# First full kernel for the two-layer block: Taylor-gated attention stand-in, SiLU FFN, on-chip NF4 quantisation and second FFN, in raw Bass with a static step schedule

A Trainium2 kernel in raw Bass, reviewed for correctness before it was run.

## The reference

~~~python
import numpy as np
import jax
import jax.numpy as jnp
def _softmax(x, axis=-1):
    return jax.nn.softmax(x, axis=axis)
def _gelu(x):
    return jax.nn.gelu(x, approximate=True)
def _silu(x):
    return jax.nn.silu(x)
def _sigmoid(x):
    return jax.nn.sigmoid(x)
def _layernorm(x, axis=-1, eps=1e-05):
    m = jnp.mean(x, axis=axis, keepdims=True)
    v = jnp.var(x, axis=axis, keepdims=True)
    return (x - m) / jnp.sqrt(v + eps)
def _scatter_add(tgt, idx, src, axis=0):
    return tgt.at[idx].add(src)
def _segment_sum(src, seg, n):
    return jax.ops.segment_sum(src, seg, n)
kernel_name = 'mk_seq_postln_d1_jaxref_r8_f57cc1'
def setup_inputs(seed: int=0):
    np.random.seed(seed)
    _w = jnp.asarray
    def _L0_attn_setup():
        import jax, jax.numpy as jnp
        import numpy as np
        B, T, H, S, F, G = (2, 256, 512, 128, 1248, 6)
        GRAD_ORDER_MIN = 4
        THD = 2.5
        key = jax.random.key(seed)
        ks = jax.random.split(key, 9)
        sc = 0.02
        hidden_states = jax.random.normal(ks[0], (B, T, H), jnp.float32)
        up_w = jax.random.normal(ks[1], (S, H), jnp.float32) * sc
        gate_w = jax.random.normal(ks[2], (S, H), jnp.float32) / np.sqrt(H)
        local_point = jax.random.normal(ks[3], (S,), jnp.float32)
        local_approx_output = jax.random.normal(ks[4], (H, S), jnp.float32) * sc
        fuse_weight = jax.random.normal(ks[5], (H, S, G), jnp.float32) * sc
        discount_factor = jnp.asarray(np.cumsum(np.log(np.arange(1, G + 1, dtype=np.float64))), jnp.float32)
        ffn_gate_w = jax.random.normal(ks[6], (F, H), jnp.float32) * sc
        ffn_up_w = jax.random.normal(ks[7], (F, H), jnp.float32) * sc
        ffn_down_w = jax.random.normal(ks[8], (H, F), jnp.float32) * sc
        return {'hidden_states': hidden_states, 'up_w': up_w, 'gate_w': gate_w, 'local_point': local_point, 'local_approx_output': local_approx_output, 'fuse_weight': fuse_weight, 'discount_factor': discount_factor, 'ffn_gate_w': ffn_gate_w, 'ffn_up_w': ffn_up_w, 'ffn_down_w': ffn_down_w}
    _L0_attn_in = _L0_attn_setup()
    def _L0_ffn_setup():
        import jax, jax.numpy as jnp
        import numpy as np
        NF4_CODE = jnp.array([-1.0, -0.6961928009986877, -0.5250730514526367, -0.39491748809814453, -0.28444138169288635, -0.18477343022823334, -0.09105003625154495, 0.0, 0.07958029955625534, 0.16093020141124725, 0.24611230194568634, 0.33791524171829224, 0.44070982933044434, 0.5626170039176941, 0.7229568362236023, 1.0], dtype=jnp.float32)
        BLOCKSIZE = 64
        def nf4_quant_dequant(w):
            shape = w.shape
            flat = w.reshape(-1, BLOCKSIZE)
            absmax = jnp.max(jnp.abs(flat), axis=1, keepdims=True)
            normalized = flat / jnp.where(absmax == 0, 1.0, absmax)
            bounds = (NF4_CODE[:-1] + NF4_CODE[1:]) * 0.5
            idx = jnp.searchsorted(bounds, normalized)
            return (NF4_CODE[idx] * absmax).reshape(shape)
        key = jax.random.key(seed)
        k1, k2, k3, kx = jax.random.split(key, 4)
        D, H = (512, 1376)
        scale = 0.02
        w1 = jax.random.normal(k1, (H, D), jnp.float32) * scale
        w2 = jax.random.normal(k2, (H, D), jnp.float32) * scale
        w3 = jax.random.normal(k3, (D, H), jnp.float32) * scale
        x = jax.random.normal(kx, (2, 256, D), jnp.float32)
        return {'x': x, 'w1': w1, 'w2': w2, 'w3': w3}
    _L0_ffn_in = _L0_ffn_setup()
    _d = {'L0_attn_hidden_states': _L0_attn_in['hidden_states'], 'L0_attn_up_w': _L0_attn_in['up_w'], 'L0_attn_gate_w': _L0_attn_in['gate_w'], 'L0_attn_local_point': _L0_attn_in['local_point'], 'L0_attn_local_approx_output': _L0_attn_in['local_approx_output'], 'L0_attn_fuse_weight': _L0_attn_in['fuse_weight'], 'L0_attn_discount_factor': _L0_attn_in['discount_factor'], 'L0_attn_ffn_gate_w': _L0_attn_in['ffn_gate_w'], 'L0_attn_ffn_up_w': _L0_attn_in['ffn_up_w'], 'L0_attn_ffn_down_w': _L0_attn_in['ffn_down_w'], 'L0_ffn_w1': _L0_ffn_in['w1'], 'L0_ffn_w2': _L0_ffn_in['w2'], 'L0_ffn_w3': _L0_ffn_in['w3']}
    _x0 = _d['L0_attn_hidden_states']
    _d['L0_attn_hidden_states'] = jax.random.normal(jax.random.fold_in(jax.random.key(seed), 1), (2, 512, 512), dtype=_x0.dtype)
    del _x0
    return _d
def reference(L0_attn_hidden_states, L0_attn_up_w, L0_attn_gate_w, L0_attn_local_point, L0_attn_local_approx_output, L0_attn_fuse_weight, L0_attn_discount_factor, L0_attn_ffn_gate_w, L0_attn_ffn_up_w, L0_attn_ffn_down_w, L0_ffn_w1, L0_ffn_w2, L0_ffn_w3):
    def _L0_attn_ref(hidden_states, up_w, gate_w, local_point, local_approx_output, fuse_weight, discount_factor, ffn_gate_w, ffn_up_w, ffn_down_w):
        import jax, jax.numpy as jnp
        import numpy as np
        B, T, H, S, F, G = (2, 256, 512, 128, 1248, 6)
        GRAD_ORDER_MIN = 4
        THD = 2.5
        approx_up = hidden_states @ up_w.T
        gate_pre = hidden_states @ gate_w.T
        delta = gate_pre - local_point
        neg_factor = jnp.where(delta > 0, 1.0, -1.0).astype(hidden_states.dtype)
        delta_abs = jnp.abs(delta)
        log_delta = jnp.log(delta_abs)
        keep = (delta_abs <= THD).astype(hidden_states.dtype)
        approx_out = approx_up @ local_approx_output.T
        for idx in range(G):
            m = idx + 1
            dterm = jnp.exp(log_delta * m - discount_factor[idx])
            if m % 2 == 1:
                dterm = dterm * neg_factor
            tmp = dterm * approx_up
            if m > GRAD_ORDER_MIN:
                tmp = tmp * keep
            approx_out = approx_out + tmp @ fuse_weight[:, :, idx].T
        ffn_out = jax.nn.silu(hidden_states @ ffn_gate_w.T) * (hidden_states @ ffn_up_w.T) @ ffn_down_w.T
        return approx_out + ffn_out
    def _L0_ffn_ref(x, w1, w2, w3):
        import jax, jax.numpy as jnp
        import numpy as np
        NF4_CODE = jnp.array([-1.0, -0.6961928009986877, -0.5250730514526367, -0.39491748809814453, -0.28444138169288635, -0.18477343022823334, -0.09105003625154495, 0.0, 0.07958029955625534, 0.16093020141124725, 0.24611230194568634, 0.33791524171829224, 0.44070982933044434, 0.5626170039176941, 0.7229568362236023, 1.0], dtype=jnp.float32)
        BLOCKSIZE = 64
        def nf4_quant_dequant(w):
            shape = w.shape
            flat = w.reshape(-1, BLOCKSIZE)
            absmax = jnp.max(jnp.abs(flat), axis=1, keepdims=True)
            normalized = flat / jnp.where(absmax == 0, 1.0, absmax)
            bounds = (NF4_CODE[:-1] + NF4_CODE[1:]) * 0.5
            idx = jnp.searchsorted(bounds, normalized)
            return (NF4_CODE[idx] * absmax).reshape(shape)
        dq1 = nf4_quant_dequant(w1)
        dq2 = nf4_quant_dequant(w2)
        dq3 = nf4_quant_dequant(w3)
        gate = jnp.einsum('bsd,hd->bsh', x, dq1)
        up = jnp.einsum('bsd,hd->bsh', x, dq2)
        h = jax.nn.silu(gate) * up
        return jnp.einsum('bsh,dh->bsd', h, dq3)
    x = L0_attn_hidden_states
    x = _layernorm(x + _L0_attn_ref(x, L0_attn_up_w, L0_attn_gate_w, L0_attn_local_point, L0_attn_local_approx_output, L0_attn_fuse_weight, L0_attn_discount_factor, L0_attn_ffn_gate_w, L0_attn_ffn_up_w, L0_attn_ffn_down_w), axis=-1)
    x = _layernorm(x + _L0_ffn_ref(x, L0_ffn_w1, L0_ffn_w2, L0_ffn_w3), axis=-1)
    return x
_drawn_inputs = setup_inputs
def setup_inputs(seed=0):
    import zlib
    import numpy as np
    out = dict(_drawn_inputs(seed))
    spreads = {}
    factors = {}
    for name, (base, spread) in spreads.items():
        noise = np.random.default_rng([zlib.crc32(name.encode()), seed]).standard_normal(out[name].shape)
        drawn = base * np.exp(spread * noise) if base else spread * noise
        out[name] = jnp.asarray(drawn.astype(out[name].dtype))
    for name, factor in factors.items():
        out[name] = (out[name] * factor).astype(out[name].dtype)
    return out
~~~

## The kernel

A first version; none has passed the check yet.

The kernel computes both post-layernorm layers on one core, with each fp32 product done as three float32r matmuls on high and low parts. NF4 rounding of w1, w2 and w3 is cut into 255 small steps, a ScalarE steep Relu plus a VectorE min-and-add each. `deal()` spreads these steps over the phases of layer 1 and layer 2 so that they fill idle time. GpSimd normalises and rescales the units, and w3 reuses the Q slots of w1/w2 units once TensorE has transposed them. All ordering is by hand-counted semaphores.

~~~python
from contextlib import ExitStack
import numpy as np
import concourse.bass as bass
from concourse import mybir
F32 = mybir.dt.float32
F32R = mybir.dt.float32r
BF16 = mybir.dt.bfloat16
ALU = mybir.AluOpType
ACT = mybir.ActivationFunctionType
AX_X = mybir.AxisListType.X
P = 128
TOK = 1024
D = 512
DC = D // P
HALF = 512
TT = TOK // P
S = 128
G = 6
F1 = 1248
F2 = 1376
C1 = -(-F1 // P)
C2 = -(-F2 // P)
KEEP_FROM = 5
THD = 2.5
EPS = 1e-5
BLOCK = 64
TINY = 1.1754943508222875e-38
CODE = np.array([-1.0, -0.6961928009986877, -0.5250730514526367, -0.39491748809814453, -0.28444138169288635,
                 -0.18477343022823334, -0.09105003625154495, 0.0, 0.07958029955625534, 0.16093020141124725,
                 0.24611230194568634, 0.33791524171829224, 0.44070982933044434, 0.5626170039176941,
                 0.7229568362236023, 1.0], dtype=np.float32)
BOUND = (CODE[:-1] + CODE[1:]) * np.float32(0.5)
NB = len(BOUND)
STEEP = 2.0 ** 60
def code_rises():
    rises = []
    for k in range(NB):
        r = np.float32(CODE[k + 1] - CODE[k])
        near = (r, np.nextafter(r, np.float32(2)), np.nextafter(r, np.float32(0)))
        rises.append(float([x for x in near if np.float32(CODE[k] + x) == CODE[k + 1]][0]))
    return rises
RISE = code_rises()
UW = 1024
PAIR = 2 * F2
W3_UNITS = [(q, a, min(UW, PAIR - a)) for q in range(2) for a in range(0, PAIR, UW)]
UNITS = C2 + len(W3_UNITS)
def unit_shape(u):
    if u < C2:
        return u, min(P, F2 - u * P), UW
    q, a, width = W3_UNITS[u - C2]
    return 3 * q + a // UW, P, width
STEPS = [(u, k) for _, u, k in sorted((NB * u + 1.8 * k, u, k) for u in range(UNITS) for k in range(NB))]
FIRST = {u: STEPS.index((u, 0)) for u in range(UNITS)}
LAST = {u: STEPS.index((u, NB - 1)) for u in range(UNITS)}
PREP = {u: max(0, FIRST[u] - 8) for u in range(UNITS)}
PREPS = {s: [u for u in range(UNITS) if PREP[u] == s] for s in range(len(STEPS))}
TERM_STEPS, PAIR_STEPS, DOWN_STEPS, FFN_STEPS = 3, 4.5, 5, 5
def deal():
    done, plan = 0, {}
    def give(key, upto):
        nonlocal done
        upto = min(len(STEPS), max(done, int(upto)))
        plan[key] = (done, upto)
        done = upto
    for m in range(G + 1):
        give(("term", m), done + TERM_STEPS)
    base = done
    for i in range(2 * C1):
        give(("pair", 1, i), base + PAIR_STEPS * (i + 1))
    for f in range(C1):
        give(("down", 1, f), done + DOWN_STEPS)
    give(("norm", 1), max(done, LAST[0] + 1))
    base = done
    for i in range(2 * C2):
        f = i // 2
        need = LAST[min(f + 1, C2 - 1)] + 1 if i % 2 == 0 else 0
        give(("pair", 2, i), max(base + FFN_STEPS * (i + 1), need))
    give(("w3", 0), LAST[C2 + 2] + 1)
    give(("w3", 1), len(STEPS))
    return plan
PLAN = deal()
JOBS = ([("pre", 0)] + [("fuse", m) for m in range(G + 1)] + [("in", f) for f in range(C1)]
        + [("out", f) for f in range(C1)] + [("nf4in", f) for f in range(C2)] + [("nf4out", f) for f in range(C2)])
JOB = {job: j for j, job in enumerate(JOBS)}
RAW_JOBS = 1 + (G + 1) + 2 * C1
RAW_SLOTS = 5
LHS = {("fuse", m): m for m in range(G + 1)}
LHS.update({("out", f): G + 1 + f for f in range(C1)})
LHS.update({("nf4out", f): G + 1 + C1 + f for f in range(C2)})
def rows(f, width):
    return min(P, width - f * P)
def build(nc, xT, xN, w_pre, w_fuse, w_in, w_out, point, discount, w1, w2, w3, ident_in, out):
    with ExitStack() as ctx:
        def sb(name, shape, dt=F32):
            return ctx.enter_context(nc.sbuf_tensor(name, shape, dt))
        def sem(name):
            return ctx.enter_context(nc.semaphore(name))
        x_hi, x_lo = sb("x_hi", [P, DC, TOK], F32R), sb("x_lo", [P, DC, TOK], F32R)
        R = sb("R", [P, TT, D])
        h = sb("h", [P, C2 * TOK])
        w_hi, w_lo = sb("w_hi", [P, 2, 1024], F32R), sb("w_lo", [P, 2, 1024], F32R)
        l_hi, l_lo = sb("l_hi", [P, 2, TOK], F32R), sb("l_lo", [P, 2, TOK], F32R)
        w3T = sb("w3T", [P, C2 * D])
        Q = sb("Q", [P, C2, UW])
        acc = sb("acc", [P, 2, UW])
        NR = 3
        relu = sb("relu", [P, NR, UW], BF16)
        amax, rcp = sb("amax", [P, UNITS, UW // BLOCK]), sb("rcp", [P, UNITS, UW // BLOCK])
        ident = sb("ident", [P, P])
        point_sb, disc, fact = sb("point_sb", [P, 1]), sb("disc", [P, G]), sb("fact", [P, G])
        stats, mv = sb("stats", [P, TT, 6]), sb("mv", [P, TT, 2])
        std = sb("std", [P, 5, TT])
        PS = ctx.enter_context(nc.psum_tensor("PS", [P, 8, 512], F32))
        xT_raw = h[:, 0:DC * TOK].rearrange("p (c t) -> p c t", c=DC)
        up, delta, ta, tb, kept = (h[:, (DC + i) * TOK:(DC + i + 1) * TOK] for i in range(5))
        term_tile = [up, ta, tb, ta, tb, ta, tb]
        def w_raw(j):
            return w3T[:, (j % RAW_SLOTS) * 1024:(j % RAW_SLOTS) * 1024 + 1024]
        def job_shape(j):
            kind, f = JOBS[j]
            if kind in ("pre",):
                return P, 2 * DC * P
            if kind == "fuse":
                return P, D
            if kind == "in":
                return P, 2 * DC * rows(f, F1)
            if kind == "nf4in":
                return P, 2 * DC * rows(f, F2)
            return rows(f, F1 if kind == "out" else F2), D
        s_point = sem("s_point")
        s_ident = sem("s_ident")
        s_x = [sem(f"s_x{c}") for c in range(DC)]
        s_R = sem("s_R")
        s_raw = [sem(f"s_raw{i}") for i in range(RAW_SLOTS)]
        s_q = [sem(f"s_q{i}") for i in range(C2)]
        s_out = sem("s_out")
        s_fact = sem("s_fact")
        s_xh, s_xl = sem("s_xh"), sem("s_xl")
        s_whi = sem("s_whi")
        s_wlo = sem("s_wlo")
        s_wlo4 = sem("s_wlo4")
        s_lhi = sem("s_lhi")
        s_llo_t = sem("s_llo_t")
        s_llo_h = sem("s_llo_h")
        s_pre = sem("s_pre")
        s_pre_read = sem("s_pre_read")
        s_t = sem("s_t")
        s_keep = sem("s_keep")
        s_pair = sem("s_pair")
        s_silu = sem("s_silu")
        s_h = sem("s_h")
        s_l_used = sem("s_l_used")
        s_tile = sem("s_tile")
        s_y = sem("s_y")
        s_st, s_ln, s_sqrt, s_norm = sem("s_st"), sem("s_ln"), sem("s_sqrt"), sem("s_norm")
        s_xtr = sem("s_xtr")
        s_prep = sem("s_prep")
        s_nrm = sem("s_nrm")
        s_relu = sem("s_relu")
        s_step = sem("s_step")
        s_dq = sem("s_dq")
        s_tr = sem("s_tr")
        s_w3tr = sem("s_w3tr")
        s_w3T = sem("s_w3T")
        block = ctx.enter_context(nc.Block())
        def wait_stage2(eng, n):
            lasts = [G, G + C1, G + C1 + C2]
            if n in lasts:
                eng.wait_ge(s_tile, TT * (lasts.index(n) + 1))
            else:
                eng.wait_ge(s_l_used, n + 1 - sum(1 for x in lasts if x < n))
        def wait_w_slot(eng, j):
            if j < 2:
                return
            kind, f = JOBS[j - 2]
            if kind == "pre":
                eng.wait_ge(s_pre, 1)
            elif kind in ("in", "nf4in"):
                eng.wait_ge(s_pair, 2 * (f + 1) + (2 * C1 if kind == "nf4in" else 0))
            else:
                wait_stage2(eng, LHS[JOBS[j - 2]])
        def lo_jobs_raw(j):
            return sum(1 for kind, _ in JOBS[:j + 1] if kind != "nf4in")
        def quant_view(u):
            slot, p, width = unit_shape(u)
            return Q[0:p, slot, 0:width]
        def scale_view(t, u):
            _, p, width = unit_shape(u)
            n = width // BLOCK
            return t[0:p, u, 0:n].unsqueeze(2).broadcast_to([p, n, BLOCK])
        @block.sync
        def _(sp):
            def load_job(j):
                kind, f = JOBS[j]
                if j >= RAW_SLOTS:
                    sp.wait_ge(s_wlo, j - RAW_SLOTS + 1)
                p, n = job_shape(j)
                src = {"pre": lambda: w_pre, "fuse": lambda: w_fuse[f], "in": lambda: w_in[:, f * 1024:f * 1024 + n],
                       "out": lambda: w_out[f * P:f * P + p, :]}[kind]()
                sp.dma_start(w_raw(j)[0:p, 0:n], src).then_inc(s_raw[j % RAW_SLOTS], 16)
            def load_unit(u):
                _, p, _ = unit_shape(u)
                sp.dma_start(Q[0:p, u, 0:D], w1[u * P:u * P + p, :]).then_inc(s_q[u], 16)
                sp.dma_start(Q[0:p, u, D:2 * D], w2[u * P:u * P + p, :]).then_inc(s_q[u], 16)
            load_job(0)
            for c in range(DC):
                sp.dma_start(xT_raw[:, c, :], xT[:, c, :]).then_inc(s_x[c], 16)
                if c == 0:
                    load_unit(0)
                    sp.dma_start(point_sb[:], point).then_inc(s_point, 16)
                    sp.dma_start(disc[:], discount.broadcast_to([P, G])).then_inc(s_point, 16)
            load_job(1)
            load_unit(1)
            for j in range(2, RAW_SLOTS):
                load_job(j)
            sp.dma_start(R[:], xN).then_inc(s_R, 16)
            sp.dma_start(ident[:], ident_in).then_inc(s_ident, 16)
            for u in range(2, C2):
                load_unit(u)
            for j in range(RAW_SLOTS, RAW_JOBS):
                load_job(j)
            for q in range(2):
                sp.wait_ge(s_tr, 3 * q + 3)
                sp.dma_start(Q[:, 3 * q:3 * q + 3, :].rearrange("p a n -> p (a n)")[:, 0:PAIR],
                             w3[q * P:(q + 1) * P, :]).then_inc(s_q[3 * q], 16)
            for t in range(TT):
                sp.wait_ge(s_norm, TT + t + 1)
                sp.dma_start(out[t * P:(t + 1) * P, :], R[:, t, :]).then_inc(s_out, 16)
            sp.wait_ge(s_out, 16 * TT)
        @block.scalar
        def _(act):
            def copy(dst, src, **kw):
                return nc.scalar.activation(dst, src, ACT.Copy, **kw)
            def step_functions(key):
                a, b = PLAN[key]
                for s in range(a, b):
                    u, k = STEPS[s]
                    _, p, width = unit_shape(u)
                    if k == 0:
                        act.wait_ge(s_nrm, u + 1)
                    if s >= NR:
                        act.wait_ge(s_step, s - NR + 1)
                    nc.scalar.activation(relu[0:p, s % NR, 0:width], quant_view(u), ACT.Relu, scale=STEEP,
                                         bias=float(-BOUND[k]) * STEEP).then_inc(s_relu, 1)
            def split_raw(j):
                p, n = job_shape(j)
                act.wait_ge(s_raw[j % RAW_SLOTS], 16 * (j // RAW_SLOTS + 1))
                wait_w_slot(act, j)
                copy(w_hi[0:p, j % 2, 0:n], w_raw(j)[0:p, 0:n]).then_inc(s_whi, 1)
            def split_h(job):
                kind, f = job
                p, n = rows(f, F1 if kind == "out" else F2), LHS[job]
                act.wait_ge(s_h, 2 * (f + 1) + (2 * C1 if kind == "nf4out" else 0))
                wait_stage2(act, n - 2)
                copy(l_hi[0:p, n % 2, :], h[0:p, f * TOK:(f + 1) * TOK]).then_inc(s_lhi, 1)
            def silu(i, layer):
                f, half, g = i // 2, i % 2, i + (layer - 1) * 2 * C1
                p, bank = rows(f, F1 if layer == 1 else F2), 2 * ((i + 1) % 3)
                act.wait_ge(s_pair, g + 1)
                if layer == 2 and i == 0:
                    act.wait_ge(s_llo_h, C1)
                nc.scalar.activation(h[0:p, f * TOK + half * HALF:f * TOK + (half + 1) * HALF], PS[0:p, bank, :],
                                     ACT.Silu).then_inc(s_silu, 1)
            act.wait_ge(s_point, 32)
            nc.scalar.activation(fact[:], disc[:], ACT.Exp, scale=-1.0).then_inc(s_fact, 1)
            for c in range(DC):
                act.wait_ge(s_x[c], 16)
                copy(x_hi[:, c, :], xT_raw[:, c, :]).then_inc(s_xh, 1)
                if c == 0:
                    split_raw(0)
            act.wait_ge(s_fact, 1)
            for m in range(G + 1):
                split_raw(JOB["fuse", m])
                act.wait_ge(s_t, m + 1)
                if m >= 2:
                    wait_stage2(act, m - 2)
                scale = {} if m == 0 else {"scale": fact[:, m - 1:m]}
                copy(l_hi[:, m % 2, :], term_tile[m], **scale).then_inc(s_lhi, 1)
                step_functions(("term", m))
            split_raw(JOB["in", 0])
            for i in range(2 * C1):
                if i % 2 == 0 and i // 2 + 1 < C1:
                    split_raw(JOB["in", i // 2 + 1])
                step_functions(("pair", 1, i))
                silu(i, 1)
            for f in range(C1):
                split_raw(JOB["out", f])
                split_h(("out", f))
                step_functions(("down", 1, f))
            step_functions(("norm", 1))
            act.wait_ge(s_ln, 1)
            nc.scalar.activation(std[:, 1, :], std[:, 0, :], ACT.Sqrt).then_inc(s_sqrt, 1)
            def split_nf4(f):
                j, m = JOB["nf4in", f], rows(f, F2)
                act.wait_ge(s_tr, f + 1)
                wait_w_slot(act, j)
                copy(w_hi[:, j % 2, 0:2 * DC * m].rearrange("p (c m) -> p c m", m=m),
                     PS[:, 6:8, :].rearrange("p b (c m) -> p (b c) m", m=P)[:, :, 0:m]).then_inc(s_whi, 1)
            split_nf4(0)
            for t in range(TT):
                act.wait_ge(s_xtr, t + 1)
                copy(x_hi[:, :, t * P:(t + 1) * P],
                     PS[:, t % 6, :].rearrange("p (c t) -> p c t", c=DC)).then_inc(s_xh, 1)
            for i in range(2 * C2):
                step_functions(("pair", 2, i))
                silu(i, 2)
                if i % 2 == 0 and i // 2 + 1 < C2:
                    split_nf4(i // 2 + 1)
            act.wait_ge(s_wlo, RAW_JOBS)
            for q in range(2):
                step_functions(("w3", q))
                for c in range(C2):
                    m, n = rows(c, F2), q * C2 + c
                    act.wait_ge(s_w3tr, n + 1)
                    dst = w3T[0:m, c * D + q * 2 * P:c * D + (q + 1) * 2 * P].rearrange("p (j r) -> p r j", r=2)
                    copy(dst, PS[0:m, 6 + n % 2, 0:2 * P].rearrange("p (r j) -> p r j", r=2)).then_inc(s_w3T, 1)
            for c in range(C2):
                j, p = JOB["nf4out", c], rows(c, F2)
                if c == 0:
                    act.wait_ge(s_w3T, 2 * C2)
                wait_w_slot(act, j)
                copy(w_hi[0:p, j % 2, 0:D], w3T[0:p, c * D:(c + 1) * D]).then_inc(s_whi, 1)
                split_h(("nf4out", c))
            for b in range(2):
                act.wait_ge(s_ln, 2 + b)
                nc.scalar.activation(std[:, 1, 4 * b:4 * b + 4], std[:, 0, 4 * b:4 * b + 4],
                                     ACT.Sqrt).then_inc(s_sqrt, 1)
        @block.vector
        def _(dve):
            v = nc.vector
            small = [0]
            def link(ins):
                small[0] += 1
                ins.then_inc(s_st, 1)
                dve.wait_ge(s_st, small[0])
            def scales(u):
                slot, p, width = unit_shape(u)
                n = width // BLOCK
                if u < C2:
                    dve.wait_ge(s_q[u], 32)
                else:
                    dve.wait_ge(s_q[3 * W3_UNITS[u - C2][0]], 48)
                v.tensor_reduce(amax[0:p, u, 0:n], quant_view(u).rearrange("p (b e) -> p b e", e=BLOCK), AX_X,
                                ALU.max, apply_absolute_value=True).then_inc(s_prep, 1)
                dve.wait_ge(s_prep, 3 * u + 1)
                v.tensor_scalar(rcp[0:p, u, 0:n], amax[0:p, u, 0:n], TINY, None, ALU.max).then_inc(s_prep, 1)
                dve.wait_ge(s_prep, 3 * u + 2)
                v.reciprocal(rcp[0:p, u, 0:n], rcp[0:p, u, 0:n]).then_inc(s_prep, 1)
            def add_steps(key):
                a, b = PLAN[key]
                for s in range(a, b):
                    for u in PREPS[s]:
                        scales(u)
                    u, k = STEPS[s]
                    _, p, width = unit_shape(u)
                    sum_, step = acc[0:p, u % 2, 0:width], relu[0:p, s % NR, 0:width]
                    dve.wait_ge(s_relu, s + 1)
                    if k == 0:
                        if u >= 2:
                            dve.wait_ge(s_dq, u - 1)
                        v.tensor_scalar(sum_, step, RISE[0], float(CODE[0]), ALU.min, ALU.add).then_inc(s_step, 1)
                    else:
                        dve.wait_ge(s_step, STEPS.index((u, k - 1)) + 1)
                        v.scalar_tensor_tensor(sum_, step, RISE[k], sum_, ALU.min, ALU.add).then_inc(s_step, 1)
            def gate_times_up(i, layer):
                f, half, g = i // 2, i % 2, i + (layer - 1) * 2 * C1
                p, bank = rows(f, F1 if layer == 1 else F2), 2 * ((i + 1) % 3)
                hv = h[0:p, f * TOK + half * HALF:f * TOK + (half + 1) * HALF]
                dve.wait_ge(s_silu, g + 1)
                v.tensor_tensor(hv, PS[0:p, bank + 1, :], hv, ALU.mult).then_inc(s_h, 1)
            def add_tiles(n0, tiles):
                for t in tiles:
                    dve.wait_ge(s_tile, n0 + t + 1)
                    v.tensor_tensor(R[:, t, :], PS[:, t, :], R[:, t, :], ALU.add).then_inc(s_y, 1)
            def layernorm(n0, y0, sq, tiles):
                a, b = tiles[0], tiles[-1] + 1
                for t in tiles:
                    dve.wait_ge(s_y, y0 + t + 1)
                    ins = v.bn_stats(stats[:, t, :], R[:, t, :])
                    small[0] += 1
                    ins.then_inc(s_st, 1)
                for t in tiles:
                    dve.wait_ge(s_st, small[0])
                    ins = v.bn_aggr(mv[:, t, :], stats[:, t, :])
                    ins.then_inc(s_st, 1)
                small[0] += len(tiles)
                dve.wait_ge(s_st, small[0])
                var, root, inv, tmp, tmp2 = (std[:, r, a:b] for r in range(5))
                v.tensor_scalar(var, mv[:, a:b, 1], EPS, None, ALU.add).then_inc(s_ln, 1)
                dve.wait_ge(s_sqrt, sq)
                link(v.reciprocal(inv, root))
                link(v.tensor_tensor(tmp, inv, inv, ALU.mult))
                link(v.tensor_tensor(tmp2, tmp, var, ALU.mult))
                link(v.tensor_scalar(tmp, tmp2, -0.5, 1.5, ALU.mult, ALU.add))
                link(v.tensor_tensor(tmp2, inv, tmp, ALU.mult))
                for t in tiles:
                    v.tensor_scalar(R[:, t, :], R[:, t, :], mv[:, t, 0:1], std[:, 4, t:t + 1], ALU.subtract,
                                    ALU.mult).then_inc(s_norm, 1)
            for c in range(DC):
                dve.wait_ge(s_xh, c + 1)
                v.tensor_tensor(x_lo[:, c, :], xT_raw[:, c, :], x_hi[:, c, :].bitcast(F32),
                                ALU.subtract).then_inc(s_xl, 1)
            dve.wait_ge(s_point, 32)
            dve.wait_ge(s_pre, 1)
            v.tensor_copy(up, PS[:, 0:2, :].rearrange("p b n -> p (b n)")).then_inc(s_t, 1)
            v.tensor_scalar(delta, PS[:, 2:4, :].rearrange("p b n -> p (b n)"), point_sb[:, 0:1], None,
                            ALU.subtract).then_inc(s_pre_read, 1)
            dve.wait_ge(s_pre_read, 1)
            v.scalar_tensor_tensor(kept, delta, THD, delta, ALU.is_le, ALU.mult).then_inc(s_keep, 1)
            dve.wait_ge(s_keep, 1)
            v.scalar_tensor_tensor(kept, delta, -THD, kept, ALU.is_ge, ALU.mult).then_inc(s_keep, 1)
            for m in range(G + 1):
                if m < G:
                    dve.wait_ge(s_t, m + 1)
                    if m >= 2:
                        dve.wait_ge(s_lhi, m)
                    if m + 1 == KEEP_FROM:
                        dve.wait_ge(s_keep, 2)
                    v.tensor_tensor(term_tile[m + 1], term_tile[m], kept if m + 1 == KEEP_FROM else delta,
                                    ALU.mult).then_inc(s_t, 1)
                dve.wait_ge(s_lhi, m + 1)
                if m == 1:
                    dve.wait_ge(s_fact, 1)
                if m >= 2:
                    wait_stage2(dve, m - 2)
                scale = 1.0 if m == 0 else fact[:, m - 1:m]
                v.scalar_tensor_tensor(l_lo[:, m % 2, :], term_tile[m], scale, l_hi[:, m % 2, :].bitcast(F32),
                                       ALU.mult, ALU.subtract).then_inc(s_llo_t, 1)
                add_steps(("term", m))
            dve.wait_ge(s_R, 16)
            add_tiles(0, range(TT))
            for i in range(2 * C1):
                add_steps(("pair", 1, i))
                gate_times_up(i, 1)
            for f in range(C1):
                add_steps(("down", 1, f))
            add_steps(("norm", 1))
            dve.wait_ge(s_y, TT)
            add_tiles(TT, range(TT))
            layernorm(0, TT, 1, range(TT))
            def lo_nf4(f):
                j, m = JOB["nf4in", f], rows(f, F2)
                dve.wait_ge(s_whi, j + 1)
                wait_w_slot(dve, j)
                n = 2 * DC * m
                v.tensor_tensor(w_lo[:, j % 2, 0:n].rearrange("p (c m) -> p c m", m=m),
                                PS[:, 6:8, :].rearrange("p b (c m) -> p (b c) m", m=P)[:, :, 0:m],
                                w_hi[:, j % 2, 0:n].bitcast(F32).rearrange("p (c m) -> p c m", m=m),
                                ALU.subtract).then_inc(s_wlo4, 1)
            lo_nf4(0)
            for t in range(TT):
                dve.wait_ge(s_xh, DC + t + 1)
                v.tensor_tensor(x_lo[:, :, t * P:(t + 1) * P],
                                PS[:, t % 6, :].rearrange("p (c t) -> p c t", c=DC),
                                x_hi[:, :, t * P:(t + 1) * P].bitcast(F32), ALU.subtract).then_inc(s_xl, 1)
            for i in range(2 * C2):
                add_steps(("pair", 2, i))
                gate_times_up(i, 2)
                if i % 2 == 0 and i // 2 + 1 < C2:
                    lo_nf4(i // 2 + 1)
            for q in range(2):
                add_steps(("w3", q))
            for b in range(2):
                tiles = range(4 * b, 4 * b + 4)
                add_tiles(2 * TT, tiles)
                layernorm(TT, 2 * TT, 2 + b, tiles)
        @block.gpsimd
        def _(pool):
            g = nc.gpsimd
            def scale_units(key):
                a, b = PLAN[key]
                for s in range(a, b):
                    for u in PREPS[s]:
                        _, p, width = unit_shape(u)
                        pool.wait_ge(s_prep, 3 * u + 3)
                        q = quant_view(u).rearrange("p (b e) -> p b e", e=BLOCK)
                        g.tensor_tensor(q, q, scale_view(rcp, u), ALU.mult).then_inc(s_nrm, 1)
                    u, k = STEPS[s]
                    if k == NB - 1:
                        _, p, width = unit_shape(u)
                        pool.wait_ge(s_step, s + 1)
                        g.tensor_tensor(quant_view(u).rearrange("p (b e) -> p b e", e=BLOCK),
                                        acc[0:p, u % 2, 0:width].rearrange("p (b e) -> p b e", e=BLOCK),
                                        scale_view(amax, u), ALU.mult).then_inc(s_dq, 1)
            def lo_raw(j):
                p, n = job_shape(j)
                pool.wait_ge(s_whi, j + 1)
                wait_w_slot(pool, j)
                g.tensor_tensor(w_lo[0:p, j % 2, 0:n], w_raw(j)[0:p, 0:n], w_hi[0:p, j % 2, 0:n].bitcast(F32),
                                ALU.subtract).then_inc(s_wlo, 1)
            def lo_h(job):
                kind, f = job
                p, n = rows(f, F1 if kind == "out" else F2), LHS[job]
                pool.wait_ge(s_lhi, n + 1)
                wait_stage2(pool, n - 2)
                g.tensor_tensor(l_lo[0:p, n % 2, :], h[0:p, f * TOK:(f + 1) * TOK],
                                l_hi[0:p, n % 2, :].bitcast(F32), ALU.subtract).then_inc(s_llo_h, 1)
            lo_raw(0)
            for m in range(G + 1):
                lo_raw(JOB["fuse", m])
                scale_units(("term", m))
            lo_raw(JOB["in", 0])
            for i in range(2 * C1):
                if i % 2 == 0 and i // 2 + 1 < C1:
                    lo_raw(JOB["in", i // 2 + 1])
                scale_units(("pair", 1, i))
            for f in range(C1):
                lo_raw(JOB["out", f])
                lo_h(("out", f))
                scale_units(("down", 1, f))
            scale_units(("norm", 1))
            for i in range(2 * C2):
                scale_units(("pair", 2, i))
            for q in range(2):
                scale_units(("w3", q))
            for c in range(C2):
                j, p = JOB["nf4out", c], rows(c, F2)
                pool.wait_ge(s_whi, j + 1)
                wait_w_slot(pool, j)
                g.tensor_tensor(w_lo[0:p, j % 2, 0:D], w3T[0:p, c * D:(c + 1) * D],
                                w_hi[0:p, j % 2, 0:D].bitcast(F32), ALU.subtract).then_inc(s_wlo, 1)
                lo_h(("nf4out", c))
        @block.tensor
        def _(pe):
            t_ = nc.tensor
            def product(dst, a_hi, a_lo, b_hi, b_lo, start, stop):
                t_.matmul(dst, a_hi, b_hi, start=start, stop=False)
                t_.matmul(dst, a_hi, b_lo, start=False, stop=False)
                return t_.matmul(dst, a_lo, b_hi, start=False, stop=stop)
            def wait_job(j):
                pe.wait_ge(s_whi, j + 1)
                if JOBS[j][0] == "nf4in":
                    pe.wait_ge(s_wlo4, JOBS[j][1] + 1)
                else:
                    pe.wait_ge(s_wlo, lo_jobs_raw(j))
            def project(j, kind, half, bank, m):
                wh = w_hi[:, j % 2, 0:2 * DC * m].rearrange("p (g c m) -> p g c m", g=2, c=DC)
                wl = w_lo[:, j % 2, 0:2 * DC * m].rearrange("p (g c m) -> p g c m", g=2, c=DC)
                for c in range(DC):
                    xs = slice(half * HALF, (half + 1) * HALF)
                    last = product(PS[0:m, bank, :], wh[:, kind, c, :], wl[:, kind, c, :], x_hi[:, c, xs],
                                   x_lo[:, c, xs], c == 0, c == DC - 1)
                return last
            def pair(i, layer, job):
                f, half, m = i // 2, i % 2, rows(i // 2, F1 if layer == 1 else F2)
                bank = 2 * ((i + 1) % 3)
                if half == 0:
                    wait_job(job)
                if i >= 3:
                    pe.wait_ge(s_h, i - 2 + (layer - 1) * 2 * C1)
                elif layer == 1:
                    pe.wait_ge(s_y, bank + 2)
                else:
                    pe.wait_ge(s_xl, DC + (4 if i == 0 else TT))
                project(job, 0, half, bank, m)
                last = project(job, 1, half, bank + 1, m)
                last.then_inc(s_pair, 1)
            def stage2(job, first, last_chunk):
                kind, f = job
                j, n = JOB[job], LHS[job]
                p = P if kind == "fuse" else rows(f, F1 if kind == "out" else F2)
                wait_job(j)
                pe.wait_ge(s_lhi, n + 1)
                if kind == "fuse":
                    pe.wait_ge(s_llo_t, n + 1)
                else:
                    pe.wait_ge(s_llo_h, n - G)
                for t in range(TT):
                    ts = slice(t * P, (t + 1) * P)
                    last = product(PS[:, t, :], l_hi[0:p, n % 2, ts], l_lo[0:p, n % 2, ts], w_hi[0:p, j % 2, 0:D],
                                   w_lo[0:p, j % 2, 0:D], first, last_chunk)
                    if last_chunk:
                        last.then_inc(s_tile, 1)
                    elif t == TT - 1:
                        last.then_inc(s_l_used, 1)
            def transpose_nf4(f):
                m = rows(f, F2)
                pe.wait_ge(s_dq, f + 1)
                if f >= 1:
                    pe.wait_ge(s_wlo4, f)
                for g_ in range(2):
                    for c in range(DC):
                        last = t_.transpose(PS[:, 6 + g_, c * P:c * P + m],
                                            Q[0:m, f, g_ * D + c * P:g_ * D + (c + 1) * P], ident[0:m, 0:m])
                last.then_inc(s_tr, 1)
            wait_job(0)
            wh0 = w_hi[:, 0, :].rearrange("p (g c m) -> p g c m", g=2, c=DC)
            wl0 = w_lo[:, 0, :].rearrange("p (g c m) -> p g c m", g=2, c=DC)
            for c in range(DC):
                pe.wait_ge(s_xh, c + 1)
                pe.wait_ge(s_xl, c + 1)
                for kind in range(2):
                    for half in range(2):
                        xs = slice(half * HALF, (half + 1) * HALF)
                        last = product(PS[:, 2 * kind + half, :], wh0[:, kind, c, :], wl0[:, kind, c, :],
                                       x_hi[:, c, xs], x_lo[:, c, xs], c == 0, c == DC - 1)
            last.then_inc(s_pre, 1)
            pe.wait_ge(s_pre_read, 1)
            for m in range(G + 1):
                stage2(("fuse", m), m == 0, m == G)
            for i in range(2 * C1):
                pair(i, 1, JOB["in", i // 2])
            pe.wait_ge(s_h, 2 * C1)
            for f in range(C1):
                stage2(("out", f), f == 0, f == C1 - 1)
            pe.wait_ge(s_ident, 16)
            pe.wait_ge(s_y, 2 * TT)
            transpose_nf4(0)
            for t in range(TT):
                pe.wait_ge(s_norm, t + 1)
                if t >= 6:
                    pe.wait_ge(s_xl, DC + t - 5)
                for c in range(DC):
                    last = t_.transpose(PS[:, t % 6, c * P:(c + 1) * P], R[:, t, c * P:(c + 1) * P], ident[:])
                last.then_inc(s_xtr, 1)
            for i in range(2 * C2):
                pair(i, 2, JOB["nf4in", i // 2])
                if i % 2 == 0 and i // 2 + 1 < C2:
                    transpose_nf4(i // 2 + 1)
            for q in range(2):
                pe.wait_ge(s_dq, C2 + 3 * (q + 1))
                tile = Q[:, 3 * q:3 * q + 3, :].rearrange("p a n -> p (a n)")
                for c in range(C2):
                    m, n = rows(c, F2), q * C2 + c
                    if n >= 2:
                        pe.wait_ge(s_w3T, n - 1)
                    else:
                        pe.wait_ge(s_wlo4, C2)
                    for r in range(2):
                        last = t_.transpose(PS[0:m, 6 + n % 2, r * P:(r + 1) * P],
                                            tile[:, r * F2 + c * P:r * F2 + c * P + m], ident[:])
                    last.then_inc(s_w3tr, 1)
            pe.wait_ge(s_h, 2 * C1 + 2 * C2)
            pe.wait_ge(s_w3T, 2 * C2)
            for c in range(C2):
                stage2(("nf4out", c), c == 0, c == C2 - 1)
def kernel(L0_attn_hidden_states, L0_attn_up_w, L0_attn_gate_w, L0_attn_local_point, L0_attn_local_approx_output,
           L0_attn_fuse_weight, L0_attn_discount_factor, L0_attn_ffn_gate_w, L0_attn_ffn_up_w, L0_attn_ffn_down_w,
           L0_ffn_w1, L0_ffn_w2, L0_ffn_w3):
    import concourse.bacc as bacc
    from concourse.bass_utils import run_bass_kernel_spmd
    def a(t):
        return np.asarray(t)
    def chunks_in(*ws):
        width = ws[0].shape[0]
        parts = []
        for f in range(-(-width // P)):
            m = min(P, width - f * P)
            both = np.stack([w[f * P:f * P + m].reshape(m, DC, P) for w in ws])
            parts.append(both.transpose(3, 0, 2, 1).reshape(P, 2 * DC * m))
        return np.ascontiguousarray(np.concatenate(parts, axis=1))
    x = a(L0_attn_hidden_states)
    x2 = x.reshape(TOK, D)
    fuse = a(L0_attn_fuse_weight)
    arrays = {
        "xT": np.ascontiguousarray(x2.T.reshape(DC, P, TOK).transpose(1, 0, 2)),
        "xN": np.ascontiguousarray(x2.reshape(TT, P, D).transpose(1, 0, 2)),
        "w_pre": chunks_in(a(L0_attn_up_w), a(L0_attn_gate_w)),
        "w_fuse": np.ascontiguousarray(np.stack([a(L0_attn_local_approx_output).T]
                                                + [fuse[:, :, g].T for g in range(G)])),
        "w_in": chunks_in(a(L0_attn_ffn_gate_w), a(L0_attn_ffn_up_w)),
        "w_out": np.ascontiguousarray(a(L0_attn_ffn_down_w).T),
        "point": a(L0_attn_local_point).reshape(S, 1),
        "discount": a(L0_attn_discount_factor).reshape(1, G),
        "w1": np.ascontiguousarray(a(L0_ffn_w1)),
        "w2": np.ascontiguousarray(a(L0_ffn_w2)),
        "w3": np.ascontiguousarray(a(L0_ffn_w3)).reshape(D // 2, PAIR),
        "ident_in": np.eye(P, dtype=np.float32),
    }
    nc = bacc.Bacc("TRN2", target_bir_lowering=False, num_devices=1)
    args = {name: nc.dram_tensor(name, v.shape, mybir.dt.from_np(v.dtype), kind="ExternalInput").ap()
            for name, v in arrays.items()}
    out = nc.dram_tensor("out", (TOK, D), F32, kind="ExternalOutput").ap()
    build(nc, **args, out=out)
    r = run_bass_kernel_spmd(nc, [arrays], core_ids=[0])
    return r.results[0]["out"].reshape(x.shape)
~~~

## The check

The check is the build for the chip, then a run in the instruction-level simulator with its race detector on. The run must end, and the outputs must be finite and agree with the reference within bounds. The ways it can end:

A. it passes
B. a data race: two accesses to the same memory (SBUF, PSUM or DRAM) that nothing orders, a PSUM bank conflict among them
C. a semaphore race: a wait that different increments can meet, or an increment or clear that is not ordered with a wait and can change what the wait sees
D. deadlock or hang: instructions wait on each other for ever, whether the build finds the cycle, the simulator stops, or the run times out
E. NaN or inf turns up in an output or on the way
F. wrong values: finite, but they differ from the reference by more than the check allows
G. a read of memory that was never written or still holds another tile's data, or an access out of bounds
H. the build refuses the kernel: no space, an operand or instruction that the hardware rules do not allow, or a check of the builder such as low-precision accumulation
I. the chip stops the program with an error

## The review, before the run

**Step schedule against the reuse of Q (least trusted).** `STEPS` sorts by `NB * u + 1.8 * k` with NB = 15.
- Before (u,0) come all steps of units up to u-2 and nine of unit u-1, so FIRST[u] = 15u - 6 for u ≥ 1.
- FIRST[11] is 159, and `PREP[u] = max(0, FIRST[u] - 8)` gives PREP[11] = 151. Unit 11 is the first w3 unit.

`deal()` hands out steps as follows.
- Seven terms at 3 steps reach 21.
- Twenty layer-1 pairs at 4.5 steps reach 111.
- Ten down chunks at 5 steps reach 161. Key ("down", 1, 8) is (151, 156).

So VectorE calls `scales(11)` inside the layer-1 down phase. It executes `dve.wait_ge(s_q[3 * W3_UNITS[u - C2][0]], 48)`, which is s_q[0] ≥ 48. `load_unit(0)` supplies only 32. The last 16 come from the w3 load, which sits behind `sp.wait_ge(s_tr, 3 * q + 3)`, that is s_tr ≥ 3.

Only `transpose_nf4` raises s_tr. TensorE reaches it after all ten `stage2(("out", f), ...)` calls and `pe.wait_ge(s_y, 2 * TT)`. The second eight s_y increments come from `add_tiles(TT, range(TT))`, which VectorE runs after every down key. VectorE therefore waits for a load that waits for VectorE.

The other engines cannot break the cycle.
- ScalarE runs at most three steps ahead. Step 154 needs s_step ≥ 152, but VectorE has done only 151 steps, so `split_raw` of out 9 is never reached.
- TensorE stops at out 9.
- GpSimd waits for s_prep ≥ 36.
- Sync waits for s_tr.

The `need` terms in `deal()` only set lower bounds. Nothing keeps layer 1 below step 151.

**What runs before that point, in search of an earlier failure.**
- Pre phase: banks 0–3 are read under s_pre. TensorE waits for `s_pre_read`, raised by the later of the two in-order VectorE reads. Safe.
- Term tiles: ta/tb reuse waits for `s_lhi` ≥ m. Same-engine reads after writes go through s_t, s_keep and s_pre_read. Safe.
- w slots: ScalarE and GpSimd both call `wait_w_slot`. A raw slot is reloaded after `s_wlo` ≥ j-4, which follows the ScalarE copy through s_whi. Safe.
- l slots: `wait_stage2` counts check out. n = 7 gives s_l_used ≥ 7 after six fuse increments and out 0; n = 6 gives s_tile ≥ 8.
- Layer-1 pairs: banks 2, 4, 0 wait for s_y ≥ 4, 6, 2. Later trips wait for s_h ≥ i-2, the release by trip i-3. Safe.
- h over xT_raw and the term tiles: the first silu follows s_pair, which follows s_y, hence all VectorE reads. Safe.
- relu ring of 3: the writer waits for s_step ≥ s-2. acc reuse waits for s_dq ≥ u-1. Safe.
- DMA counts: the two loads sharing s_q[u] or s_point are waited for at 32, the sum. This respects the DMA page of the Trainium skill, where only the full count means the data landed.

**Numerics.** The steep Relu is at most about 2^61, finite in bf16. Each RISE is exact in fp32, so code sums are exact. Multiplying by a reciprocal instead of dividing may flip an element lying on a bound, with small effect. Powers, factorials and the keep mask match the reference.

**Build.** Tensors take about 212,100 bytes per partition. The Trainium skill's SBUF page gives about 208 KiB (212,992 bytes) usable, so it fits narrowly. The float biases on Relu and the scale pointer on Copy are the constructs a builder might refuse; nothing shown says it does.

Chances: A 2%, B 3%, C 1%, D 84%, E 1%, F 1%, G 1%, H 6%, I 1%.

Forecast: D

## The result

The version deadlocked.

~~~text
DeadlockException: Deadlock detected!
simulate(): machine quiescent with 12 timeline(s) still parked — deadlock:
  core 0 I-134: parked on SemWait { wait: SyncWait { sync_type: semaphore, id: 153, ant_name: Some("s_tr"), wait_mode: sem_ge_imm, wait_value: Some(3), wait_reg: None }, receive_overhead_ns: 0 }
  core 0 I-1693: parked on SemWait { wait: SyncWait { sync_type: semaphore, id: 112, ant_name: Some("s_q0"), wait_mode: sem_ge_imm, wait_value: Some(48), wait_reg: None }, receive_overhead_ns: 7 }
  core 0 I-1695: parked on DeviceAcquire { device: Engine { engine: DVE, component: WAIT_STAGE }, role: OTHER, parts: DeviceParts { mask: 65535, mode: 0 } }
  core 0 I-1697: parked on DeviceAcquire { device: Engine { engine: DVE, component: WAIT_STAGE }, role: OTHER, parts: DeviceParts { mask: 65535, mode: 0 } }
  core 0 I-1699: parked on DeviceAcquire { device: Engine { engine: DVE, component: WAIT_STAGE }, role: OTHER, parts: DeviceParts { mask: 65535, mode: 0 } }
  core 0 I-2434: parked on SemWait { wait: SyncWait { sync_type: semaphore, id: 148, ant_name: Some("s_prep"), wait_mode: sem_ge_imm, wait_value: Some(36), wait_reg: None }, receive_overhead_ns: 35 }
  core 0 I-2436: parked on DeviceAcquire { device: Engine { engine: Pool, component: WAIT_STAGE }, role: OTHER, parts: DeviceParts { mask: 65535, mode: 0 } }
  core 0 I-2438: parked on DeviceAcquire { device: Engine { engine: Pool, component: WAIT_STAGE }, role: OTHER, parts: DeviceParts { mask: 65535, mode: 0 } }
  core 0 I-3565: parked on SemWait { wait: SyncWait { sync_type: semaphore, id: 127, ant_name: Some("s_whi"), wait_mode: sem_ge_imm, wait_value: Some(28), wait_reg: None }, receive_overhead_ns: 12 }
  core 0 I-649: parked on SemWait { wait: SyncWait { sync_type: semaphore, id: 151, ant_name: Some("s_step"), wait_mode: sem_ge_imm, wait_value: Some(152), wait_reg: None }, receive_overhead_ns: 8 }
  core 0 I-651: parked on DeviceAcquire { device: Engine { engine: Activation, component: WAIT_STAGE }, role: OTHER, parts: DeviceParts { mask: 65535, mode: 0 } }
  core 0 I-653: parked on DeviceAcquire { device: Engine { engine: Activation, component: WAIT_STAGE }, role: OTHER, parts: DeviceParts { mask: 65535, mode: 0 } }
  Core 0: ACT waits for DVE, DVE waits for SP, SP waits for PE, PE waits for ACT.
  Core 0: ACT is stuck at I-649 (Activation, kernel.py:243): s_step (Sem151) is 151 and must be >= 152. DVE I-1700 (TensorScalarPtr, kernel.py:364) would add 1, but comes 4 instructions after I-1693, where DVE is stuck; 103 more instructions would add to it.
[cut]
~~~

## The repair

A later version passed the same check. Against the failing version:

~~~diff
--- before.py
+++ after.py
@@ -54,7 +54,7 @@
 LAST = {u: STEPS.index((u, NB - 1)) for u in range(UNITS)}
 PREP = {u: max(0, FIRST[u] - 8) for u in range(UNITS)}
 PREPS = {s: [u for u in range(UNITS) if PREP[u] == s] for s in range(len(STEPS))}
-TERM_STEPS, PAIR_STEPS, DOWN_STEPS, FFN_STEPS = 3, 4.5, 5, 5
+TERM_STEPS, PAIR_STEPS, DOWN_STEPS, FFN_STEPS = 3, 4.25, 4, 5
 def deal():
     done, plan = 0, {}
     def give(key, upto):
@@ -74,7 +74,8 @@
     for i in range(2 * C2):
         f = i // 2
         need = LAST[min(f + 1, C2 - 1)] + 1 if i % 2 == 0 else 0
-        give(("pair", 2, i), max(base + FFN_STEPS * (i + 1), need))
+        most = PREP[C2] if i < 3 else PREP[C2 + 3] if i < 9 else len(STEPS)
+        give(("pair", 2, i), min(max(base + FFN_STEPS * (i + 1), need), most))
     give(("w3", 0), LAST[C2 + 2] + 1)
     give(("w3", 1), len(STEPS))
     return plan
~~~

## Which parts matter

Each of these was run through the same check:

- only the part of the repair at lines 57 to 57 (from `TERM_STEPS, PAIR_STEPS, DOWN_STEPS, FFN_STEPS = 3, 4.5, 5, 5`) of the failing version: passed the check
- only the part of the repair at lines 77 to 77 (from `give(("pair", 2, i), max(base + FFN_STEPS * (i + 1), need))`) of the failing version: deadlocked, as before

## Why

The fault is a step budget that sends VectorE to a w3 unit while layer 1 still runs. The waits themselves are consistent; `deal()` puts one of them in the wrong phase.

**Where the budget lands.**
- With `NB * u + 1.8 * k`, each unit u ≥ 1 starts at step 15u − 6, so FIRST[11] = 159. The line `PREP = {u: max(0, FIRST[u] - 8) for u in range(UNITS)}` gives PREP[11] = 151.
- Unit 11 is the first w3 unit, because C2 = 11.
- `TERM_STEPS, PAIR_STEPS, DOWN_STEPS, FFN_STEPS = 3, 4.5, 5, 5` hands out 7·3 = 21 steps, then 20·4.5 up to 111, then ten times 5 up to 161.
- Key ("down", 1, 8) is therefore (151, 156), and `scales(11)` runs inside it.

**Code order on each engine.**
- VectorE: the wait for s_q[0] ≥ 48 is in down trip 8. `add_tiles(TT, range(TT))` comes after the whole down loop.
- Sync: `sp.wait_ge(s_tr, 3 * q + 3)` stands in front of the w3 load that brings s_q[0] from 32 to 48.
- TensorE: `stage2` of out 9, which is job 27, stands before `transpose_nf4(0)`, the first place that raises s_tr.
- ScalarE: step 154, in down trip 8, stands before `split_raw` of out 9.

**The cycle.** VectorE waits for Sync's load (`s_q0`, 48). Sync waits for TensorE's third transpose (`s_tr`, 3). TensorE waits for job 27's high part (`s_whi`, 28). ScalarE owes that part, but is held at step 154, which needs s_step ≥ 154 − 3 + 1 = 152. VectorE has finished steps 0 to 150, so s_step is 151, as the tool reports. GpSimd is parked on `s_prep` ≥ 3·11 + 3 = 36, which is also unit 11.

Had ScalarE got past this, TensorE would, by the code, still have waited at out 9 for GpSimd's low part of job 27, which stands behind GpSimd's wait on `s_prep`. After out 9, `pe.wait_ge(s_y, 2 * TT)` waits for VectorE directly. No run shows either.

**What the repair does.** The rates at line 57 decide it; alone they pass.
- Layer 1 now ends at 21 + 85 + 40 = 146, so step 151 falls in layer 2.
- With line 57 alone, pair (2, 0) is (146, 151), and `scales(11)` runs in trip 1.
- The third transpose follows TensorE's pair 2. That pair needs `split_nf4(1)` and `lo_nf4(1)`, both at the end of trip 0, and `if i >= 3:` spares it the s_h wait. It can therefore run while VectorE waits in trip 1.
- Unit 14 is prepared at step 196, in trip 10. It needs the sixth transpose, after pair 8. By the waits, pair 8 needs VectorE only up to trip 6.

This is a cure: no wait was removed, and the order became possible. The fit is exact, though. A layer 1 ending at 147 would put step 151 into trip 0, ahead of `lo_nf4(1)`, and by the same count would hang without the cap (not run).

**The line-77 part alone still deadlocks.** It touches only ("pair", 2, i), and layer 1 has already dealt step 151; `give` never goes back below `done`. Beside the new rates, `most` lowers only trips 1 and 2, from 156 and 161 to 151. Its second limit, 196, never binds. It guards layer 2 against other rates and is not needed for the pass.

The runs do not split the two changed rates. By arithmetic, 4.25 alone ends at 156 and 4 alone ends at 151. Without the cap, either would hang (not run).

## On a chip

It would hang a chip too: the cycle consists only of semaphore waits in four in-order instruction streams and does not depend on timing. This rests on the code's wait order and on the Trainium skill's page Debugging Trainium Hangs, which lists an unsatisfiable set of semaphore waits as a cause of kernel hangs; no chip run is shown.

## The review in hindsight

The review was right on the letter and on the place. The deciding step was to turn the schedule into numbers: PREP[11] = 151 set against "Key ("down", 1, 8) is (151, 156)". It then asked who raises s_q[0] above the 32 that `load_unit(0)` supplies.

Its side predictions match the tool's values: s_step ≥ 152 with 151 reached, s_prep ≥ 36, and TensorE stopped at out 9. It also saw that the `need` terms "only set lower bounds", which is the gap that the repair's line 77 addresses for layer 2.

It first closed the loop through s_y and VectorE. The tool's cycle closes one stage earlier, from TensorE through ScalarE to VectorE; the review listed that link as well. No real flaw shows.

## What to carry to other kernels

When background work is dealt into phases by tuned rates, compute for every piece the phase in which its first wait falls, and check that on every engine along the way nothing ahead of the increment it needs depends on work behind that wait. A lower bound on progress is not enough: work whose input reuses a buffer must also not be dealt ahead of what that buffer's release needs from the waiting engine, whether a cap or the counted rates hold it back. Recount whenever a rate changes; here 161 steps dealt by the end of layer 1 hung and 146 passed, with no wait altered.
